# A change to a kernel

A Trainium2 kernel in Tile. Each change is traced through the code before it is run; then its result is given, and at the end why.

## The kernel

This version passes the check below.

~~~python
from contextlib import ExitStack
import concourse.bass as bass
import concourse.tile as tile
from concourse import mybir
from concourse.bass import ds, ts
from concourse.masks import make_identity, make_upper_triangular
from concourse._compat import with_exitstack
F32 = mybir.dt.float32
I32 = mybir.dt.int32
U32 = mybir.dt.uint32
AF = mybir.ActivationFunctionType
ALU = mybir.AluOpType
AX = mybir.AxisListType
P = 128
HEADS = 16
HD = 16
VW = HD + 1
LN_EPS = 1e-5
DEN_EPS = 1e-6
@with_exitstack
def kernel_body(
    ctx: ExitStack,
    tc: tile.TileContext,
    x: bass.AP,
    wq: bass.AP,
    wk: bass.AP,
    wv: bass.AP,
    wo: bass.AP,
    bq: bass.AP,
    bk: bass.AP,
    bv: bass.AP,
    bo: bass.AP,
    rw: bass.AP,
    w1: bass.AP,
    b1: bass.AP,
    w2: bass.AP,
    b2: bass.AP,
    out: bass.AP,
):
    nc = tc.nc
    B, S, D = x.shape
    E, _, F = w1.shape
    TB = 512
    NT = TB // P
    NCC = D // P
    NFC = F // P
    NB = S // TB
    NG = 4
    HH = HEADS // 2
    const = ctx.enter_context(tc.tile_pool(name="const", bufs=1))
    wpool = ctx.enter_context(tc.tile_pool(name="weights", bufs=1))
    keep = ctx.enter_context(tc.tile_pool(name="keep", bufs=1))
    grp = ctx.enter_context(tc.tile_pool(name="grp", bufs=2))
    moe = ctx.enter_context(tc.tile_pool(name="moe", bufs=2))
    dram = ctx.enter_context(tc.tile_pool(name="dram", bufs=1, space=bass.MemoryType.DRAM))
    one = ctx.enter_context(tc.tile_pool(name="one", bufs=1))
    two = ctx.enter_context(tc.tile_pool(name="two", bufs=2))
    small = ctx.enter_context(tc.tile_pool(name="small", bufs=3))
    ps_a = ctx.enter_context(tc.tile_pool(name="ps_a", bufs=4, space=bass.MemoryType.PSUM))
    ps_h = ctx.enter_context(tc.tile_pool(name="ps_h", bufs=2, space=bass.MemoryType.PSUM))
    ps_y = ctx.enter_context(tc.tile_pool(name="ps_y", bufs=2, space=bass.MemoryType.PSUM))
    ST = 256
    GROUPS = ((0, 8), (8, 16))
    GROUP_TILES = [(hi - lo) * NT for lo, hi in GROUPS]
    SLOT_TILES = [(2 * n * P + E * (ST - 1)) // ST for n in GROUP_TILES]
    group_of = {n: g for g, (lo, hi) in enumerate(GROUPS) for n in range(lo, hi)}
    blocks = [(b, i * TB) for b in range(B) for i in range(NB)]
    def load_x(n: int):
        b, s0 = blocks[n]
        xt = two.tile([P, NT, D], F32, tag="x", name=f"x_{n}")
        nc.scalar.dma_start(xt, x[b, s0 : s0 + TB, :].rearrange("(t p) d -> p t d", p=P))
        return xt
    xs = {0: load_x(0)}
    def load_square(w, name):
        t = wpool.tile([P, NCC, D], F32, tag=name, name=name)
        nc.sync.dma_start(t, w.rearrange("(cc p) o -> p cc o", p=P))
        return t
    wq_sb = load_square(wq, "wq_sb")
    wk_sb = load_square(wk, "wk_sb")
    wv_sb = load_square(wv, "wv_sb")
    wo_sb = load_square(wo, "wo_sb")
    bq_sb = const.tile([P, NCC], F32, tag="bq", name="bq_sb")
    nc.scalar.dma_start(bq_sb, bq)
    bk_sb = const.tile([P, NCC], F32, tag="bk", name="bk_sb")
    nc.scalar.dma_start(bk_sb, bk)
    bv_bc = const.tile([P, D], F32, tag="bv", name="bv_bc")
    nc.scalar.dma_start(bv_bc, bv.partition_broadcast(P))
    bo_bc = const.tile([P, D], F32, tag="bo", name="bo_bc")
    nc.scalar.dma_start(bo_bc, bo.partition_broadcast(P))
    rw_sb = const.tile([P, NCC, E], F32, tag="rw", name="rw_sb")
    nc.scalar.dma_start(rw_sb, rw.rearrange("(cc p) e -> p cc e", p=P))
    b1_sb = const.tile([P, E * NFC], F32, tag="b1", name="b1_sb")
    nc.scalar.dma_start(b1_sb, b1)
    ident = const.tile([P, P], F32, tag="ident", name="ident")
    make_identity(nc, ident)
    causal = const.tile([P, P], F32, tag="causal", name="causal")
    make_upper_triangular(nc, causal)
    own = const.tile([P, HH, VW], F32, tag="own", name="own")
    nc.gpsimd.memset(own, 1.0)
    nc.gpsimd.affine_select(
        out=own, in_=own, compare_op=ALU.is_ge, fill=0.0, base=0,
        pattern=[[-HD, HH], [0, VW]], channel_multiplier=1,
    )
    nc.gpsimd.affine_select(
        out=own, in_=own, compare_op=ALU.is_ge, fill=0.0, base=HD - 1,
        pattern=[[HD, HH], [0, VW]], channel_multiplier=-1,
    )
    parity = const.tile([P, 2], F32, tag="parity", name="parity")
    for par in range(2):
        nc.vector.tensor_reduce(parity[:, par : par + 1], own[:, par::2, 0], AX.X, ALU.add)
    prio = const.tile([P, E], F32, tag="prio", name="prio")
    for e in range(E):
        nc.vector.memset(prio[:, e : e + 1], float(E - e))
    ones = const.tile([P, P], F32, tag="ones", name="ones")
    nc.vector.memset(ones, 1.0)
    before = const.tile([P, P], F32, tag="before", name="before")
    nc.vector.tensor_tensor(before, causal, ident, ALU.subtract)
    NK = max(max(SLOT_TILES), max(GROUP_TILES) * P // ST) + 1
    count = const.tile([P, NK], F32, tag="count", name="count")
    nc.gpsimd.iota(
        count, pattern=[[1, NK]], base=0, channel_multiplier=0,
        allow_small_or_imprecise_dtypes=True,
    )
    eps_sb = const.tile([P, 1], F32, tag="eps", name="eps_sb")
    nc.vector.memset(eps_sb, LN_EPS)
    v1 = const.tile([P, NT, HEADS, VW], F32, tag="v1", name="v1")
    nc.vector.memset(v1, 1.0)
    state = const.tile([P, NCC, HH, VW], F32, tag="state", name="state")
    def transposed(src, dst):
        for cc in range(NCC):
            pt = ps_a.tile([P, NT, P], F32, tag="ps", name="pt")
            for t in range(NT):
                nc.tensor.transpose(pt[:, t, :], src[:, t, ts(cc, P)], ident)
            nc.scalar.copy(dst[:, cc, :], pt.rearrange("p t i -> p (t i)"))
    def layernorm(src, dst):
        st = small.tile([P, NT, 6], F32, tag="st", name="st")
        mv = small.tile([P, NT, 2], F32, tag="mv", name="mv")
        for t in range(NT):
            nc.vector.bn_stats(st[:, t, :], src[:, t, :])
            nc.vector.bn_aggr(mv[:, t, :], st[:, t, :])
        rstd = small.tile([P, NT], F32, tag="rstd", name="rstd")
        nc.scalar.activation(rstd, mv[:, :, 1], AF.Sqrt, bias=eps_sb)
        nc.vector.reciprocal(rstd, rstd)
        for t in range(NT):
            nc.vector.tensor_scalar(
                dst[:, t, :], src[:, t, :], mv[:, t, 0:1], rstd[:, t : t + 1],
                ALU.subtract, ALU.mult,
            )
    def elu1(ps, bias, dst):
        ex = two.tile([P, TB], F32, tag="ex", name="ex")
        nc.vector.tensor_scalar(ex, ps, bias, 0.0, ALU.add, ALU.min)
        re = two.tile([P, TB], F32, tag="re", name="re")
        nc.scalar.activation(re, ps, AF.Relu, bias=bias)
        nc.scalar.activation(ex, ex, AF.Exp)
        nc.vector.tensor_tensor(dst, ex, re, ALU.add)
    kept = {}
    x1s = [
        dram.tile([P, NT, D], F32, tag=f"x1d{n}", name=f"x1d_{n}") for n in range(len(blocks))
    ]
    chosen = {}
    def attention(n: int):
        b, s0 = blocks[n]
        xt = xs.pop(n)
        xn = one.tile([P, NT, D], F32, tag="xn", name=f"xn_{n}")
        layernorm(xt, xn)
        xb = xt
        nc.gpsimd.tensor_tensor(
            xb, xt, bo_bc.unsqueeze(1).to_broadcast([P, NT, D]), ALU.add
        )
        yield
        xnT = one.tile([P, NCC, TB], F32, tag="xnT", name=f"xnT_{n}")
        transposed(xn, xnT)
        if n + 1 < len(blocks):
            xs[n + 1] = load_x(n + 1)
        yield
        qT = one.tile([P, NCC, TB], F32, tag="qT", name=f"qT_{n}")
        kT = one.tile([P, NCC, TB], F32, tag="kT", name=f"kT_{n}")
        for w, bias, dst in ((wk_sb, bk_sb, kT), (wq_sb, bq_sb, qT)):
            for m in range(NCC):
                pp = ps_a.tile([P, TB], F32, tag="ps", name="pp")
                for cc in range(NCC):
                    nc.tensor.matmul(
                        pp, w[:, cc, ts(m, P)], xnT[:, cc, :],
                        start=(cc == 0), stop=(cc == NCC - 1),
                    )
                elu1(pp, bias[:, m : m + 1], dst[:, m, :])
        qM = one.tile([P, NCC, 2, TB], F32, tag="qM", name=f"qM_{n}")
        for m in range(NCC):
            for par in range(2):
                nc.vector.tensor_scalar_mul(
                    qM[:, m, par, :], qT[:, m, :], parity[:, par : par + 1]
                )
        yield
        for t2 in range(NT // 2):
            pv = ps_a.tile([P, 2, D], F32, tag="ps", name="pv")
            for j in range(2):
                for cc in range(NCC):
                    nc.tensor.matmul(
                        pv[:, j, :], xnT[:, cc, ts(2 * t2 + j, P)], wv_sb[:, cc, :],
                        start=(cc == 0), stop=(cc == NCC - 1),
                    )
            for j in range(2):
                nc.vector.tensor_tensor(
                    v1[:, 2 * t2 + j, :, 0:HD],
                    pv[:, j, :].rearrange("p (h d) -> p h d", d=HD),
                    bv_bc.rearrange("p (h d) -> p h d", d=HD),
                    ALU.add,
                )
        k_tok = one.tile([P, NT, D], F32, tag="k_tok", name=f"k_tok_{n}")
        for t2 in range(NT // 2):
            pk = ps_a.tile([P, 2, D], F32, tag="ps", name="pk")
            for j in range(2):
                for m in range(NCC):
                    nc.tensor.transpose(
                        pk[:, j, ts(m, P)], kT[:, m, ts(2 * t2 + j, P)], ident
                    )
            nc.scalar.copy(k_tok[:, 2 * t2 : 2 * t2 + 2, :], pk)
        if s0 == 0:
            nc.vector.memset(state, 0.0)
        yield
        vals = one.tile([P, NT, D], F32, tag="vals", name=f"vals_{n}")
        for c in range(NT):
            at = two.tile([P, NG, NCC, 2, P], F32, tag="at", name="at")
            scores = [
                ps_a.tile([P, NCC, 2, P], F32, tag="ps", name=f"sc_{g}") for g in range(NG)
            ]
            for m in range(NCC):
                for g in range(NG):
                    rows = slice(32 * g, 32 * g + 32)
                    nc.tensor.matmul(
                        scores[g][:, m, :, :], kT[rows, m, ts(c, P)],
                        qM[rows, m, :, ts(c, P)], start=True, stop=True,
                    )
            for g in range(NG):
                nc.vector.tensor_tensor(
                    at[:, g].rearrange("p m r i -> p (m r) i"),
                    scores[g].rearrange("p m r i -> p (m r) i"),
                    causal.unsqueeze(1).to_broadcast([P, NCC * 2, P]),
                    ALU.mult,
                )
            yield
            po = ps_a.tile([P, HEADS, VW], F32, tag="ps", name="po")
            for m in range(NCC):
                nc.tensor.matmul(
                    po[:, m * HH : (m + 1) * HH, :], qT[:, m, ts(c, P)], state[:, m],
                    start=True, stop=False, skip_group_check=True,
                )
                for k in range(HH):
                    nc.tensor.matmul(
                        po[:, m * HH + k, :], at[:, k // 2, m, k % 2, :],
                        v1[:, c, m * HH + k, :],
                        start=False, stop=(k == HH - 1), skip_group_check=True,
                    )
            pu = ps_a.tile([P, NCC, HH, VW], F32, tag="ps", name="pu")
            for m in range(NCC):
                nc.tensor.matmul(
                    pu[:, m], k_tok[:, c, ts(m, P)], v1[:, c, m * HH : (m + 1) * HH, :],
                    start=True, stop=True,
                )
            du = two.tile([P, NCC, HH * VW], F32, tag="du", name="du")
            nc.vector.tensor_tensor(
                du,
                pu.rearrange("p m h w -> p m (h w)"),
                own.rearrange("p h w -> p (h w)").unsqueeze(1).to_broadcast([P, NCC, HH * VW]),
                ALU.mult,
            )
            state_f = state.rearrange("p m h w -> p m (h w)")
            nc.vector.tensor_tensor(state_f, state_f, du, ALU.add)
            rden = small.tile([P, HEADS], F32, tag="rden", name="rden")
            nc.vector.tensor_scalar_add(rden, po[:, :, HD], DEN_EPS)
            nc.vector.reciprocal(rden, rden)
            nc.vector.tensor_tensor(
                vals[:, c, :].rearrange("p (h d) -> p h d", d=HD),
                po[:, :, 0:HD],
                rden.unsqueeze(2).to_broadcast([P, HEADS, HD]),
                ALU.mult,
            )
            yield
        valsT = one.tile([P, NCC, TB], F32, tag="xnT", name=f"valsT_{n}")
        transposed(vals, valsT)
        acc = keep.tile([P, NT, D], F32, tag="x1", bufs=2, name=f"x1_{n}")
        for t2 in range(NT // 2):
            px = ps_a.tile([P, 2, D], F32, tag="ps", name="px")
            for j in range(2):
                for cc in range(NCC):
                    nc.tensor.matmul(
                        px[:, j, :], valsT[:, cc, ts(2 * t2 + j, P)], wo_sb[:, cc, :],
                        start=(cc == 0), stop=(cc == NCC - 1),
                    )
            pair = slice(2 * t2, 2 * t2 + 2)
            nc.vector.tensor_tensor(acc[:, pair, :], px, xb[:, pair, :], ALU.add)
        yield
        xn2 = keep.tile([P, NT, D], F32, tag="xn2", bufs=8, name=f"xn2_{n}")
        layernorm(acc, xn2)
        yield
        xn2T = one.tile([P, NCC, TB], F32, tag="xn2T", name=f"xn2T_{n}")
        transposed(xn2, xn2T)
        router(n, xn2T)
        nc.sync.dma_start(x1s[n], acc)
        kept[n] = xn2
        yield
    def router(n: int, xn2T):
        g = group_of[n]
        lo = GROUPS[g][0]
        if n == lo:
            chosen[g] = (
                grp.tile([P, GROUP_TILES[g], 2, E], F32, tag="sel", name=f"sel_{g}"),
                grp.tile([P, GROUP_TILES[g], 2], F32, tag="wt", name=f"wt_{g}"),
            )
        tiles = slice((n - lo) * NT, (n - lo + 1) * NT)
        pl = ps_a.tile([P, NT, E], F32, tag="ps", name="pl")
        for t in range(NT):
            for cc in range(NCC):
                nc.tensor.matmul(
                    pl[:, t, :], xn2T[:, cc, ts(t, P)], rw_sb[:, cc, :],
                    start=(cc == 0), stop=(cc == NCC - 1),
                )
        lg = small.tile([P, NT, E], F32, tag="lg", name="lg")
        nc.vector.tensor_copy(lg, pl)
        def wide(v):
            return v.unsqueeze(2).to_broadcast([P, NT, E])
        prio_b = prio.unsqueeze(1).to_broadcast([P, NT, E])
        tops = []
        for r in range(2):
            top = small.tile([P, NT], F32, tag=f"top{r}", name="top")
            nc.vector.tensor_reduce(top, lg, AX.X, ALU.max)
            eq = small.tile([P, NT, E], F32, tag=f"eq{r}", name="eq")
            nc.vector.tensor_tensor(eq, lg, wide(top), ALU.is_equal)
            nc.vector.tensor_tensor(eq, eq, prio_b, ALU.mult)
            first = small.tile([P, NT], F32, tag=f"first{r}", name="first")
            nc.vector.tensor_reduce(first, eq, AX.X, ALU.max)
            sel = chosen[g][0][:, tiles, r, :]
            nc.vector.tensor_tensor(sel, eq, wide(first), ALU.is_equal)
            if r == 0:
                nc.vector.scalar_tensor_tensor(lg, sel, -3.0e38, lg, ALU.mult, ALU.add)
            tops.append(top)
        ed = small.tile([P, NT], F32, tag="ed", name="ed")
        nc.vector.tensor_tensor(ed, tops[1], tops[0], ALU.subtract)
        nc.scalar.activation(ed, ed, AF.Exp)
        p1 = chosen[g][1][:, tiles, 0]
        den = small.tile([P, NT], F32, tag="den", name="den")
        nc.vector.tensor_scalar_add(den, ed, 1.0)
        nc.vector.reciprocal(p1, den)
        nc.vector.tensor_tensor(chosen[g][1][:, tiles, 1], ed, p1, ALU.mult)
    placed = {}
    def place(g: int):
        lo, hi = GROUPS[g]
        T, K = GROUP_TILES[g], SLOT_TILES[g]
        sel, wt = chosen[g]
        sel_f = sel.rearrange("p t k e -> p (t k e)")
        M = 2 * T
        rank = grp.tile([P, M, E], F32, tag="rank", bufs=1, name=f"rank_{g}")
        total = grp.tile([P, E, M], F32, tag="total", bufs=1, name=f"total_{g}")
        for c in range(0, M * E, 512):
            w = min(512, M * E - c)
            pr = ps_a.tile([P, w], F32, tag="ps", name="pr")
            nc.tensor.matmul(pr, before, sel_f[:, c : c + w], start=True, stop=True)
            nc.vector.tensor_copy(rank.rearrange("p m e -> p (m e)")[:, c : c + w], pr)
            pt = ps_a.tile([P, w], F32, tag="ps", name="ptot")
            nc.tensor.matmul(pt, ones, sel_f[:, c : c + w], start=True, stop=True)
            nc.vector.tensor_copy(
                total[:, :, c // E : (c + w) // E].rearrange("p e m -> p m e"),
                pt.rearrange("p (m e) -> p m e", e=E),
            )
        total_f = total.rearrange("p e m -> p (e m)")
        run = grp.tile([P, E, M], F32, tag="run", bufs=1, name=f"run_{g}")
        run_f = run.rearrange("p e m -> p (e m)")
        nc.vector.tensor_tensor_scan(run_f, total_f, total_f, 0.0, ALU.add, ALU.bypass)
        ends = small.tile([P, E + 1], F32, tag="ends", name="ends")
        nc.vector.memset(ends[:, 0:1], 0.0)
        nc.vector.tensor_copy(ends[:, 1 : E + 1], run[:, :, M - 1])
        num = small.tile([P, E], F32, tag="num", name="num")
        nc.vector.tensor_tensor(num, ends[:, 1 : E + 1], ends[:, 0:E], ALU.subtract)
        J = T * P // ST
        steps = small.tile([P, J], F32, tag="steps", name="steps")
        nc.vector.tensor_scalar_mul(steps, count[:, 0:J], float(ST))
        more = grp.tile([P, E, J], F32, tag="more", bufs=1, name="more")
        nc.vector.tensor_tensor(
            more, num.unsqueeze(2).to_broadcast([P, E, J]),
            steps.unsqueeze(1).to_broadcast([P, E, J]), ALU.is_gt,
        )
        nt = small.tile([P, E], F32, tag="nt", name="nt")
        nc.vector.tensor_reduce(nt, more, AX.X, ALU.add)
        upto = small.tile([P, E], F32, tag="upto", name="upto")
        nc.vector.tensor_tensor_scan(upto, nt, nt, 0.0, ALU.add, ALU.bypass)
        shift = small.tile([P, E], F32, tag="shift", name="shift")
        nc.vector.tensor_tensor(shift, upto, nt, ALU.subtract)
        nc.vector.scalar_tensor_tensor(
            shift, shift, float(ST), ends[:, 0:E], ALU.mult, ALU.subtract
        )
        nc.vector.tensor_tensor(run_f, run_f, total_f, ALU.subtract)
        nc.vector.tensor_tensor(
            run, run, shift.unsqueeze(2).to_broadcast([P, E, M]), ALU.add
        )
        nc.vector.tensor_tensor(rank, rank, run.rearrange("p e m -> p m e"), ALU.add)
        nc.vector.tensor_tensor(rank, rank, sel.rearrange("p t k e -> p (t k) e"), ALU.mult)
        slot_f = grp.tile([P, M], F32, tag="slot_f", bufs=1, name=f"slot_f_{g}")
        nc.vector.tensor_reduce(slot_f, rank, AX.X, ALU.add)
        slot = grp.tile([P, M], U32, tag="slot", name=f"slot_{g}")
        nc.vector.tensor_copy(slot, slot_f)
        own_e = grp.tile([P, K, E], F32, tag="own_e", bufs=1, name="own_e")
        nc.vector.tensor_tensor(
            own_e, upto.unsqueeze(1).to_broadcast([P, K, E]),
            count[:, 0:K].unsqueeze(2).to_broadcast([P, K, E]), ALU.is_le,
        )
        te_f = small.tile([P, K], F32, tag="te_f", name="te_f")
        nc.vector.tensor_reduce(te_f, own_e, AX.X, ALU.add)
        nc.vector.tensor_scalar_min(te_f, te_f, float(E - 1))
        te = grp.tile([P, K], I32, tag="te", name=f"te_{g}")
        nc.vector.tensor_copy(te, te_f)
        nc.vector.tensor_tensor(
            own_e, te_f.unsqueeze(2).to_broadcast([P, K, E]),
            count[:, 0:E].unsqueeze(1).to_broadcast([P, K, E]), ALU.is_equal,
        )
        b1t = grp.tile([P, K, NFC], F32, tag="b1t", name=f"b1t_{g}")
        b1_v = b1_sb.rearrange("p (e f) -> p f e", f=NFC)
        for f in range(NFC):
            prod = grp.tile([P, K, E], F32, tag="prod", bufs=1, name="prod")
            nc.vector.tensor_tensor(
                prod, own_e, b1_v[:, f, :].unsqueeze(1).to_broadcast([P, K, E]), ALU.mult
            )
            nc.vector.tensor_reduce(b1t[:, :, f], prod, AX.X, ALU.add)
        yield
        for n in range(lo, hi):
            xn2 = kept[n]
            for t in range(NT):
                for k in range(2):
                    m = ((n - lo) * NT + t) * 2 + k
                    nc.gpsimd.indirect_dma_start(
                        out=rows[g][:, :],
                        out_offset=bass.IndirectOffsetOnAxis(ap=slot[:, m : m + 1], axis=0),
                        in_=xn2[:, t, :], in_offset=None,
                    )
        placed[g] = (slot, te, b1t, wt)
    rows = [dram.tile([k * ST, D], F32, tag=f"rows{g}", name=f"rows_{g}") for g, k in enumerate(SLOT_TILES)]
    ys = [dram.tile([k * ST, D], F32, tag=f"ys{g}", name=f"ys_{g}") for g, k in enumerate(SLOT_TILES)]
    zero = const.tile([P, ST // P * D], F32, tag="zero", name="zero")
    nc.vector.memset(zero, 0.0)
    def clear(g: int):
        for k in range(SLOT_TILES[g]):
            nc.sync.dma_start(
                rows[g][ts(k, ST), :].rearrange("(a p) d -> p a d", p=P),
                zero.rearrange("p (a d) -> p a d", d=D),
            )
    NS = ST // P
    def experts(g: int):
        slot, te, b1t, wt = placed[g]
        K = SLOT_TILES[g]
        def fetch(k):
            e = nc.sync.value_load(te[0:1, k : k + 1], min_val=0, max_val=E - 1)
            xs_t = moe.tile([P, NS, D], F32, tag="xs", bufs=3, name=f"xs_{g}_{k}")
            nc.sync.dma_start(xs_t, rows[g][ts(k, ST), :].rearrange("(a p) d -> p a d", p=P))
            w1t = moe.tile([P, NCC, F], F32, tag="w1", bufs=2, name=f"w1_{g}_{k}")
            nc.sync.dma_start(
                w1t, w1[ds(e, 1), :, :].rearrange("o (cc p) f -> p (o cc) f", p=P)
            )
            w2t = moe.tile([P, NFC, D], F32, tag="w2", bufs=2, name=f"w2_{g}_{k}")
            nc.sync.dma_start(
                w2t, w2[ds(e, 1), :, :].rearrange("o (fc p) d -> p (o fc) d", p=P)
            )
            b2t = moe.tile([P, D], F32, tag="b2", bufs=2, name=f"b2_{g}_{k}")
            nc.sync.dma_start(b2t, b2[ds(e, 1), :].to_broadcast([P, D]))
            return xs_t, w1t, w2t, b2t
        def turned(k, xs_t):
            xT = moe.tile([P, NCC, ST], F32, tag="xT", name=f"xT_{g}_{k}")
            pt = ps_h.tile([P, NCC, NS, P], F32, tag="ph", name="pt")
            for cc in range(NCC):
                for a in range(NS):
                    nc.tensor.transpose(pt[:, cc, a, :], xs_t[:, a, ts(cc, P)], ident)
            nc.vector.tensor_copy(
                xT.rearrange("p c s -> p (c s)"), pt.rearrange("p c a s -> p (c a s)")
            )
            return xT
        def hidden(k, xT, w1t):
            hT = moe.tile([P, NFC, ST], F32, tag="hT", name=f"hT_{g}_{k}")
            for f2 in range(NFC // 2):
                ph = ps_h.tile([P, 2, ST], F32, tag="ph", name="ph")
                for j in range(2):
                    f = 2 * f2 + j
                    for cc in range(NCC):
                        nc.tensor.matmul(
                            ph[:, j, :], w1t[:, cc, ts(f, P)], xT[:, cc, :],
                            start=(cc == 0), stop=(cc == NCC - 1),
                        )
                for j in range(2):
                    f = 2 * f2 + j
                    nc.scalar.activation(
                        hT[:, f, :], ph[:, j, :], AF.Gelu, bias=b1t[:, k, f : f + 1]
                    )
            return hT
        def output(k, hT, w2t, b2t):
            py = ps_y.tile([P, NS, D], F32, tag="py", name="py")
            for a in range(NS):
                for f in range(NFC):
                    nc.tensor.matmul(
                        py[:, a, :], hT[:, f, ts(a, P)], w2t[:, f, :],
                        start=(f == 0), stop=(f == NFC - 1),
                    )
            yt = moe.tile([P, NS, D], F32, tag="y", bufs=2, name=f"y_{g}_{k}")
            nc.vector.tensor_tensor(
                yt, py, b2t.unsqueeze(1).to_broadcast([P, NS, D]), ALU.add
            )
            nc.sync.dma_start(ys[g][ts(k, ST), :].rearrange("(a p) d -> p a d", p=P), yt)
        got = {k: fetch(k) for k in range(2)}
        xT = turned(0, got[0][0])
        last = None
        for k in range(K):
            if k + 2 < K:
                got[k + 2] = fetch(k + 2)
            xs_t, w1t, w2t, b2t = got.pop(k)
            hT = hidden(k, xT, w1t)
            if k + 1 < K:
                xT = turned(k + 1, got[k + 1][0])
            yield
            if last is not None:
                output(*last)
            last = (k, hT, w2t, b2t)
            yield
        output(*last)
    def combine(g: int):
        lo, hi = GROUPS[g]
        slot, te, b1t, wt = placed[g]
        for n in range(lo, hi):
            b, s0 = blocks[n]
            x1 = moe.tile([P, NT, D], F32, tag="x1l", name=f"x1l_{n}")
            nc.sync.dma_start(x1, x1s[n])
            for t in range(NT):
                i = (n - lo) * NT + t
                got = moe.tile([P, 2, D], F32, tag="got", bufs=4, name=f"got_{n}_{t}")
                for k in range(2):
                    m = 2 * i + k
                    nc.gpsimd.indirect_dma_start(
                        out=got[:, k, :], out_offset=None, in_=ys[g][:, :],
                        in_offset=bass.IndirectOffsetOnAxis(ap=slot[:, m : m + 1], axis=0),
                    )
                for k in range(2):
                    nc.vector.scalar_tensor_tensor(
                        x1[:, t, :], got[:, k, :], wt[:, i, k : k + 1], x1[:, t, :],
                        ALU.mult, ALU.add,
                    )
            nc.sync.dma_start(
                out[b, s0 : s0 + TB, :].rearrange("(t p) d -> p t d", p=P), x1
            )
            yield
    def run_all(it):
        for _ in it:
            pass
    clear(0)
    for n in range(*GROUPS[0]):
        run_all(attention(n))
    run_all(place(0))
    clear(1)
    first = GROUPS[1][0]
    for n in range(first, first + 2):
        run_all(attention(n))
    work = experts(0)
    for n in range(first + 2, GROUPS[1][1]):
        for i, _ in enumerate(attention(n)):
            if i % 2:
                next(work, None)
    run_all(place(1))
    run_all(work)
    done = combine(0)
    for i, _ in enumerate(experts(1)):
        if i % 8 == 7:
            next(done, None)
    run_all(done)
    run_all(combine(1))
_OUTS = [((4, 2048, 256), 'float32')]
def kernel(**inputs):
    import numpy as _np
    import concourse.bacc as _bacc
    import concourse.tile as _tile
    from concourse import mybir as _mybir
    from concourse.bass_utils import run_bass_kernel_spmd as _run
    g = {k: _np.asarray(v) for k, v in inputs.items()}
    host = {
        'x': g['L0_attn_x'],
        'wq': g['L0_attn_Wq'],
        'wk': g['L0_attn_Wk'],
        'wv': g['L0_attn_Wv'],
        'wo': g['L0_attn_Wo'],
        'bq': g['L0_attn_bq'].reshape(-1, 128).T,
        'bk': g['L0_attn_bk'].reshape(-1, 128).T,
        'bv': g['L0_attn_bv'],
        'bo': g['L0_attn_bo'],
        'rw': g['L0_ffn_router_w'].T,
        'w1': g['L0_ffn_w1'].transpose(0, 2, 1),
        'b1': g['L0_ffn_b1'].reshape(-1, 128).T,
        'w2': g['L0_ffn_w2'].transpose(0, 2, 1),
        'b2': g['L0_ffn_b2'],
    }
    nc = _bacc.Bacc("TRN2", target_bir_lowering=False, num_devices=1)
    arrays, args = {}, []
    for name, a in host.items():
        a = _np.ascontiguousarray(a)
        arrays[f"in_{name}_dram"] = a
        args.append(nc.dram_tensor(f"in_{name}_dram", a.shape, _mybir.dt.from_np(a.dtype), kind="ExternalInput").ap())
    for i, (shape, dtype) in enumerate(_OUTS):
        dt = _mybir.dt.from_np(_np.dtype(dtype))
        args.append(nc.dram_tensor(f"out_{i}_dram", shape, dt, kind="ExternalOutput").ap())
    with _tile.TileContext(nc) as tc:
        kernel_body(tc, *args)
    r = _run(nc, [arrays], core_ids=[0])
    got = tuple(r.results[0][f"out_{i}_dram"] for i in range(len(_OUTS)))
    return got[0]
~~~

## The check

Each version is built for the chip and then run in the instruction-level simulator with its race detector on. The run must end, and the outputs must be finite and agree with the reference within bounds. A version can fail by a data race, a semaphore race, a deadlock, NaN or inf, wrong values, a read of memory that it has not written, or a refusal by the build. The simulator fills memory that was never written with NaN and refuses most reads of bytes that still belong to an earlier tile. Tile gives a tile its slot at its first write; tiles of one tag take their slots in the order in which the code first writes them, while other ready work may be reordered; a deadlock over slots is found when the kernel is built. The race detector takes semaphore waits and drains, with what follows from them, as order. Queue order serves between TensorE's matmuls and transposes, except in the row-tile case below; on another engine it does not order a compute instruction's write after an earlier compute instruction's read, whatever the distance. It also counts as data races, when nothing orders them, two engines on one PSUM bank and 32-partition quadrant, reads included; two matmuls from different row tiles of one tiling mode into one bank and quadrant; and two Pool instructions in which different Q7 cores both read or both write the same 16 partitions, the cores being counted from each operand's start partition. A wait on an engine's compute instruction covers its earlier compute instructions. Most reads of SBUF or PSUM bytes last written under another tensor's name are refused, padding included.

## Change 1, to the kernel above

~~~diff
--- before.py
+++ after.py
@@ -426,11 +426,14 @@
             for t in range(NT):
                 for k in range(2):
                     m = ((n - lo) * NT + t) * 2 + k
-                    nc.gpsimd.indirect_dma_start(
+                    sc = nc.gpsimd.indirect_dma_start(
                         out=rows[g][:, :],
                         out_offset=bass.IndirectOffsetOnAxis(ap=slot[:, m : m + 1], axis=0),
                         in_=xn2[:, t, :], in_offset=None,
                     )
+                    sc = getattr(sc, "ins", sc)
+                    tc.declare_no_dep(sc, group=f"rows{g}", reason="distinct rows")
+                    tc.add_to_no_dep_group(f"rows{g}", sc)
         placed[g] = (slot, te, b1t, wt)
     rows = [dram.tile([k * ST, D], F32, tag=f"rows{g}", name=f"rows_{g}") for g, k in enumerate(SLOT_TILES)]
     ys = [dram.tile([k * ST, D], F32, tag=f"ys{g}", name=f"ys_{g}") for g, k in enumerate(SLOT_TILES)]
@@ -545,11 +548,9 @@
     def run_all(it):
         for _ in it:
             pass
-    clear(0)
     for n in range(*GROUPS[0]):
         run_all(attention(n))
     run_all(place(0))
-    clear(1)
     first = GROUPS[1][0]
     for n in range(first, first + 2):
         run_all(attention(n))
~~~

### Trace

1. The hunks, in order.
   - Hunk 1, in `place(g)`: each `nc.gpsimd.indirect_dma_start` into `rows[g]` is held in `sc`, unwrapped by `getattr(sc, "ins", sc)`, and entered in the no-dep group `rows{g}`. It touches DRAM tile `rows_g`, indices `slot[:, m]` and source `xn2`.
   - Hunk 2, in the driver: `clear(0)` is removed. It wrote zeros to all of `rows_0` on the sync queue.
   - Hunk 2 again: `clear(1)` is removed, the same for `rows_1`. `clear`, `zero` and its memset remain, now without a reader.

2. Names in hunk 1. `sc` is local to `place`; the scores in `attention` are the list `scores`, whose tile names `sc_0` to `sc_3` are only strings. `rows` is assigned after `def place` but before `run_all(place(0))`, so the closure finds it. No operand of the DMA changes: SBUF source [128, 256] F32, a U32 offset column, DRAM destination. This closes for names and operands.

3. Do the scatters of one group hit distinct rows? For a choice, `slot` is `rank` (earlier tokens in its tile, from `before`), plus `run - total` (all choices of earlier experts, and earlier tiles of that expert), plus `shift`. `shift = (upto - nt) * ST - ends[:, 0:E]` moves each expert to a multiple of 256. With `num` = 300, `steps` 0 and 256 are exceeded, so `nt` = 2 and 512 rows are reserved. The rows are therefore distinct within an expert and between experts. First trip n=0, t=0, k=0 gives m=0; a middle trip n=4, t=0, k=0 gives m=32; the last of group 0, n=7, t=3, k=1, gives m=63.

4. Does dropping the order among scatters make a race? The Trainium skill says that two DMAs on one queue are not ordered and that a repeated destination row is the danger. Step 3 shows no repeated row, so the actual bytes are disjoint. Whether the detector takes the whole `rows[g][:, :]` as written by each scatter is not printed, nor are the bodies of the two group calls. A race is possible on that ground but not shown.

5. Do the later fetches still wait for the scatters? `nc.sync.dma_start(xs_t, rows[g][ts(k, ST), :]...)` is not entered in the group by any printed line, and the group names only scatters. How Tile treats a reader of several grouped writers is not printed. Nothing here shows the edge lost, so the question stays without a finding.

6. Who writes `rows_0` now? Before, `clear(0)` ran for k = 0 to `SLOT_TILES[0]-1`, each DMA writing 256 rows of zeros, then the scatters overwrote the chosen rows. Now only the scatters write. B=4, S=2048, TB=512 give 16 blocks; a group has 8 blocks, so `GROUP_TILES` = 32 and the scatters number 64, each with 128 rows: 8192 rows.

7. How many rows exist? `SLOT_TILES = (2*32*128 + E*255)//256`. E is not printed, but two different experts are chosen per token, so E is at least 2. For E=2 that is 8702//256 = 33 tiles, or 8448 rows; for E=4, 9212//256 = 35 tiles, or 8960 rows. So at least 256 rows of `rows_g` are never written, for any routing. They are the tails of partly filled expert tiles and any wholly unused tiles.

8. Are those rows read? `experts(g)` runs `for k in range(K)` with `K = SLOT_TILES[g]`; fetches 0 and 1 come first, and `if k + 2 < K` fetches up to K-1. Each fetch reads all 256 rows of tile k. Every row of `rows_g` is thus read, the unwritten ones among them. The first trip meets them if expert 0's count is under 256; the last tile is met at the latest. Nothing skips an unused tile: `te_f` is only clamped to E-1.

9. Could the values be harmless? `combine` gathers only `ys[g]` rows named by `slot`, so padding rows are not wanted in the output. That does not prevent the read: the DMA's source is never-written DRAM, NaN by the check's statement; were it carried into `xs_t`, `turned` would feed it to TensorE and then to `hidden` and `output`. The NaN on the way is a consequence of the read.

10. Waits that left with `clear`: only the write-after-write order of the scatters behind the zeroing, which nothing else uses. The unread `zero` tile is harmless.

11. Weighing. The unwritten read of steps 7 and 8 is certain on every schedule and routing; a scatter race rests on unprinted builder and detector behaviour. The forecast is a failure by reading padding rows of `rows_0` that nothing has written, in `fetch` of `experts(0)`, with NaN as its symptom.

Verdict before the run: it reads memory that it has not written, or goes out of bounds (chance of passing: 4 in 100).

### Result

The version produced NaN or inf.

~~~text
NonfiniteError: rows_0_165 has 64768 nan elements, 98.828125%
~~~

## Trying a fix

Steps 7 and 8 found this fault. The 64768 NaN elements of `rows_0_165` are 98.828125% of 65536, one 256-by-256 fetch: 253 rows NaN and 3 written, likely an expert's tail. The removed `clear` calls supplied the padding; a repair must fill it for both groups.

~~~diff
--- before.py
+++ after.py
@@ -549,7 +549,9 @@
         for _ in it:
             pass
+    clear(0)
     for n in range(*GROUPS[0]):
         run_all(attention(n))
     run_all(place(0))
+    clear(1)
     first = GROUPS[1][0]
     for n in range(first, first + 2):
~~~

Both DRAM tiles are zeroed in full before their scatters, so padding rows read as zeros, and the ungrouped clears should keep their order before the grouped scatters. The risk is what the NaN hid: whole-tensor scatter outputs without order among them may count as races, or a fetch may wait for too few scatters. No pool grows. Those unprinted group semantics leave the chance moderate. Chance of passing: 66 in 100.

The patched version passed the check.

The run confirms that defined padding ends the failure and that the grouped scatters pass with it; the patched version was not run on a chip. The patch cures the fault. It gives up the whole second hunk, so only the dropped order among scatters remains of the change. `clear(1)` was not tested alone, as the message names only `rows_0`. How the clears stay ordered before grouped scatters rests on unprinted group code.

## Why change 1 failed

The deciding rule, that memory never written holds NaN, comes from the check's description. Before the change `clear(0)` and `clear(1)` wrote every row of both tiles ahead of the scatters, so a load of a whole 256-row tile met either a routed row or a zero.

On a chip (not run) the padding would hold leftover HBM bytes. Its own `ys` rows are never gathered, but `nc.tensor.transpose(pt[:, cc, a, :], xs_t[:, a, ts(cc, P)], ident)` puts padding and real tokens in one operation. The Trainium skill's TensorE page describes a transpose as a matmul against identity; whether a NaN in one row would reach others was not tested, so harm there is unclear.

The trace in hindsight. The forecast was right about the cause; the check reported it as non-finite values rather than as a refused read. Steps 7 and 8 decided it, and their counts hold.

Step 10 is false in "only the write-after-write order": each `clear` DMA also waited for `nc.vector.memset(zero, 0.0)`, a harmless loss, and the fetches waited for the zeros they read in the padding rows. The fault itself is that those zeros are no longer written.

Steps 4 and 5 rested on unprinted group behaviour. The patched version keeps the grouped scatters, so in the simulator neither a scatter race nor a lost reader edge appeared; the chip is not settled. Step 9's path into TensorE is not shown, since the message names `rows_0_165` itself.

To carry over. When a change removes the zeroing of a padded scatter buffer, count the rows the scatters write against the rows later loads read in whole tiles. Padding whose results are never gathered is still read.
